# A change to a kernel

A Trainium2 kernel in raw Bass. Each change is traced through the code before it is run; then its result is given, and at the end why.

## The inputs

From the reference program:

~~~python
kernel_name = 'mk_flamingo_gated_d1_seqx_r2_d109e3'
~~~

The reference program's inputs, by name, type and shape:

~~~text
x: float32 [8, 512, 2048]
ctx_4096: float32 [8, 512, 2048]
mask_Bx1x4096_ff1: float32 [8, 1, 2048]
g_xattn: float32 [1]
g_ffn: float32 [1]
L0_xattn_Wq: float32 [256, 512]
L0_xattn_bq: float32 [256]
L0_xattn_Wk: float32 [256, 512]
L0_xattn_bk: float32 [256]
L0_xattn_Wv: float32 [256, 512]
L0_xattn_bv: float32 [256]
L0_xattn_Wo: float32 [512, 256]
L0_xattn_bo: float32 [512]
L0_ffn_W_res: float32 [16, 2048]
L0_ffn_W_pre: float32 [4, 2048]
L0_ffn_W_post: float32 [4, 2048]
L0_ffn_H_res_base: float32 [4, 4]
L0_ffn_H_pre_base: float32 [4]
L0_ffn_H_post_base: float32 [4]
L0_ffn_gate: float32 [1]
L0_ffn_W_branch: float32 [512, 512]
~~~

## The kernel

This version passes the check below. Parts that the changes do not touch are left out, as marked.

~~~python
from contextlib import ExitStack
import concourse.bass as bass
from concourse import mybir
F32 = mybir.dt.float32
BF16 = mybir.dt.bfloat16
ALU = mybir.AluOpType
ACT = mybir.ActivationFunctionType
AX = mybir.AxisListType
P = 128
B, D, S = 8, 512, 2048
W = 128
HEADS, DH = 8, 32
# ... lines 13 to 17 left out
NC = S // CH
WPC = CH // W
UPC = WPC * ET
UNITS = NC * UPC
NG = B * NC
NU = B * UNITS
# ... lines 24 to 27 left out
N = 4
# ... lines 29 to 32 left out
RETURN = 25
# ... lines 34 to 43 left out
HI_CTX_AT, LOW_CTX_AT = [0, 0, 1, 1], [1, 2, 2, 3]
T_AT, LOGITS_AT, SELECT_AT = [3, 3, 4, 4], 5, 9
SQUARES_AT = [3, 3, 4, 4]
STAT_AT = UPC + SQUARES_AT[-1]
SOFTMAX_AT = UPC + SELECT_AT + 1
SINK_AT = SOFTMAX_AT + 5
SINK = [(it, it + 1) for it in range(1, RETURN, 2)] + [(RETURN, None), (None, None)]
SINK += [(it, it + 1) for it in range(RETURN + 1, ITERS, 2)]
COEF_AT = SINK_AT + len(SINK)
RETURN_AT = SINK_AT + SINK.index((RETURN, None))
BESIDE = dict(load=-8, first=-6, xpre=-5, pre=-3, branch_0=0, branch_1=1, out_0=-1, out_1=0,
              stream_1=0, stream_2=1, y=2, stream_3=4, pair_1=5, pair_2=6, pair_3=7, store_0=5, store_1=8)
BEHIND = dict(load=-5, first=-3, xpre=-3, pre=-2, branch_0=-1, branch_1=-1, out_0=-1, out_1=0,
              stream_1=0, stream_2=1, y=2, stream_3=3, pair_1=3, pair_2=4, pair_3=5, store_0=4, store_1=6)
LAST_BESIDE = B - 3
TILE_AT = {(f, t): UNITS * (f + 1) + 54 + UPC * t for f in range(LAST_BESIDE + 1) for t in range(DT)}
TILE_AT.update({(B - 2, t): NU + SINK_AT - 1 + 6 * t for t in range(DT)})
TILE_AT.update({(B - 1, t): NU + SINK_AT + len(SINK) + 1 + 6 * t for t in range(DT)})
assert COEF_AT < 54
LAST = TILE_AT[B - 1, DT - 1] + UPC
XS = DT * 4
XSN = 4
def chunk_step(g):
    return g // UPC, g % UPC
def at_step(g, lead, table):
    return [((g - r) // UPC - lead, i) for i, r in enumerate(table)
            if (g - r) % UPC == 0 and 0 <= (g - r) // UPC - lead < NG]
def ffn_at(g, e, width=1):
    f = (g - e) // UNITS - 1
    return [f] if (g - e) % UNITS == 0 and 0 <= f < B else []
def tiles_at(g, part):
    return [(f, t) for (f, t), at in TILE_AT.items()
            if g == at + (BESIDE if f <= LAST_BESIDE else BEHIND)[part]]
def sink_at(g):
    for f in range(B):
        n = g - UNITS * (f + 1) - SINK_AT
        if 0 <= n < len(SINK):
            return f, SINK[n]
    return None, (None, None)
def stat_steps(b):
    if b == 1:
        return [p - 1 for p in range(XS)]
    return [UNITS * (b - 1) + UPC * (p // 4 - 2) + (1, 3, 4, 5)[p % 4] for p in range(XS)]
STAT_PIECES = {}
for _b in range(1, B):
    for _p, _g in enumerate(stat_steps(_b)):
        STAT_PIECES.setdefault(_g, []).append((_b, _p))
# ... lines 91 to 104 stand in the diff
BANKED = [x for g in range(FIRST, LAST) for x in banked_at(g)]
PLACE = {x: n for n, x in enumerate(BANKED)}
def bcast(ap, axis, n):
    ap = ap.unsqueeze(axis)
    shape = list(ap.shape)
    shape[axis] = n
    return ap.broadcast_to(shape)
class Chain:
    def __init__(self, eng, sem):
        self.eng, self.sem, self.n = eng, sem, 0
    def link(self, ins):
        self.n += 1
        ins.then_inc(self.sem, 1)
        self.eng.wait_ge(self.sem, self.n)
def program(nc, x, ctx4, mask_bc, mask_t, gates, wq_t, bq, wk_t, bk, wv_t, bv, wo_t, bo, wf_t, base,
            w_branch, ident, stack_i, eye4, out):
    with ExitStack() as ctx:
        def sb(name, shape, dt=F32):
            return ctx.enter_context(nc.sbuf_tensor(name, shape, dt))
        def ps(name):
            return ctx.enter_context(nc.psum_tensor(name, [P, 512], F32))
        def sem(name):
            return ctx.enter_context(nc.semaphore(name))
        x1c = sb("x1c", [P, DT, CH])
        x1t = [sb("x1t_even", [P, S]), sb("x1t_odd", [P, S])]
        x1d = nc.dram_tensor("x1_dram", [B, D, S], F32)
        xs = sb("xs", [P, XSN, 512])
        xc = sb("xc", [P, DT, CH])
        ctx_raw = sb("ctx_raw", [P, DT, CH])
        ctx_hl = sb("ctx_hl", [P, 2, DT, CH], BF16)
        x_hl = sb("x_hl", [P, 2, 2, DT, CH], BF16)
        q_hl = sb("q_hl", [P, 2, ET, CH], BF16)
        k_hl = sb("k_hl", [P, 2, ET, CH], BF16)
        q_st = sb("q_st", [P, 2, ET, HPT, CH], BF16)
        k_st = sb("k_st", [P, 2, ET, HPT, CH], BF16)
        v_t = sb("v_t", [P, 2, WPC, E])
        probs = sb("probs", [P, 2, HPT * W])
        o_sb = sb("o_sb", [P, 2, ET, CH])
        g_sb = sb("g_sb", [P, 2, CH])
        maskbc = sb("maskbc", [P, NC, CH])
        neg_rows = sb("neg_rows", [NG, CH], BF16)
        key_bias = sb("key_bias", [P, B, S // W])
        wq = sb("wq", [P, 2, DT, E], BF16)
# ... lines 148 to 195 left out
        pre = sb("pre", [P, 3, DT, N])
# ... lines 197 to 202 left out
        mask_rows = otile[0][0:NG, 0, :]
# ... lines 204 to 302 left out
        def _(sp):
# ... lines 304 to 316 left out
            def store_x1(H):
                for i in range(2):
                    sp.wait_ge(x1_added[i], 16 * (H + 1))
                sp.dma_start(x1dr[H // NC, :, :, cols(H)], x1c[:]).then_inc(x1_stored, 16)
# ... lines 321 to 332 left out
            def stack(G, dst, blocks):
                for r, (src, part) in enumerate(blocks):
                    for h in range(HPT):
                        sp.dma_start(dst[r * DH:(r + 1) * DH, G % 2, :, h, :],
                                     src[h * DH:(h + 1) * DH, part, :, :]).then_inc(stack_loaded[G % 2], 16)
# ... lines 338 to 358 left out
            for g in range(FIRST, LAST):
                G, r = chunk_step(g)
                b, u = divmod(g, UNITS)
                if r == 0 and 1 <= G + 2 < NG:
                    sp.wait_ge(x_split, DT * (G + 2))
                    load_xc(G + 2)
                if r == 2 and 0 <= G - 2 < NG:
# ... lines 366 to 368 left out
                for f, t in tiles_at(g, "load"):
                    load_x1t(f, t)
                if r == 3 and 0 <= G + 1 < NG:
                    sp.wait_ge(qk_ready, 4 * (G + 1) + 2)
                    stack(G + 1, q_st, ((q_hl, 0), (q_hl, 1), (q_hl, 0)))
                if r == 5 and 0 <= G + 1 < NG:
# ... lines 375 to 380 left out
                if r == 6 and 1 <= G + 2 < NG:
                    sp.wait_ge(ctx_split, G + 2)
                    load_ctx(G + 2)
                if r == 7 and NC <= G + 4 and G + 3 < NG:
# ... lines 385 to 387 left out
                for done, t in tiles_at(g, "store_0"):
                    store(done, t, 0)
                for done, t in tiles_at(g, "store_1"):
# ... lines 391 to 394 left out
        def _(pool):
# ... lines 396 to 400 left out
            def split_ctx(G, t):
                pool.wait_ge(ctx_hi, DT * G + t + 1)
                ins = nc.gpsimd.tensor_tensor(ctx_hl[:, 1, t, :], ctx_raw[:, t, :], ctx_hl[:, 0, t, :], ALU.subtract)
                if t == DT - 1:
                    ins.then_inc(ctx_split, 1)
            def low_gelu(G, et):
                pool.wait_ge(gelu_hi, ET * G + et + 1)
                nc.gpsimd.tensor_tensor(o_part(G, et, 1), g_sb[:, et, :], o_part(G, et, 0), ALU.subtract
                                        ).then_inc(gelu_done, 1)
            def add_x(G, h):
                pool.wait_ge(wo_read, DT * G + 2 * h + 2)
                if G:
                    pool.wait_ge(x1_added[h], 16 * G)
                b = G // NC
                pool.dma_start(x1c[:, 2 * h:2 * h + 2, :], xr[b, :, 2 * h:2 * h + 2, cols(G)],
                               accum_op=ALU.add).then_inc(x1_added[h], 16)
# ... lines 417 to 432 left out
            def stat_b(f, part):
                r = rb[:, f % 3]
                if part == 0:
# ... lines 436 to 447 left out
                elif part == 1:
                    pool.wait_ge(rs_req, 2 * f + 1)
                    pool.wait_ge(rs_done, 4 * f + 2)
                    newton(r[:, 3, :], r[:, 2, :], r[:, 0, :], r[:, 1, :])
                    cp.link(nc.gpsimd.tensor_tensor(r[:, 6, :], r[:, 7, :], r[:, 3, :], ALU.mult))
                    cp.link(nc.gpsimd.tensor_tensor(r[:, 4, :], r[:, 3, :], r[:, 3, :], ALU.mult))
                    cp.link(nc.gpsimd.tensor_tensor(r[:, 4, :], r[:, 4, :], r[:, 8, :], ALU.mult))
                    nc.gpsimd.tensor_scalar(r[:, 4, :], r[:, 4, :], RMS_EPS, None, ALU.add).then_inc(rs_req, 1)
                else:
                    pool.wait_ge(rs_req, 2 * f + 2)
                    pool.wait_ge(rs_done, 4 * f + 4)
                    newton(r[:, 5, :], r[:, 2, :], r[:, 4, :], r[:, 1, :])
                    nc.gpsimd.tensor_tensor(r[:, 5, :], r[:, 5, :], r[:, 3, :], ALU.mult).then_inc(rb_ready, 1)
            def scale(f, it, half):
                pool.wait_ge(scale_made, HALVES * f + 2 * (it - 1) + half)
                v = bcast(sa[:], 3, N) if half else bcast(sv[:], 2, N)
                nc.gpsimd.tensor_tensor(kp[:], ke[:], v, ALU.mult).then_inc(kp_made, 1)
            def scale_at(f, its, part):
                it, half = its[part // 2], part % 2
                if (it, half) in SCALED and f < B - 1:
                    scale(f, it, half)
            def coefficients(f):
                pool.wait_ge(scale_made, HALVES * (f + 1))
                flat = kp[:].rearrange("p t i j -> p t (i j)")
                cp.link(nc.gpsimd.tensor_tensor(kp[:], kp[:], bcast(sv[:], 2, N), ALU.mult))
                cp.link(nc.gpsimd.tensor_scalar(flat, flat, gt[:, 2:3], None, ALU.mult))
                cp.link(nc.gpsimd.tensor_tensor(flat, flat, bcast(eye_g[:], 1, DT), ALU.add))
                cp.link(nc.gpsimd.tensor_scalar(flat, flat, gt[:, 1:2], None, ALU.mult))
                cp.link(nc.gpsimd.tensor_tensor(rows2[:], kp[:, :, :, 0:2], kp[:, :, :, 2:4], ALU.add))
                cp.link(nc.gpsimd.tensor_tensor(rows1[:], rows2[:, :, :, 0], rows2[:, :, :, 1], ALU.add))
                cp.link(nc.gpsimd.tensor_tensor(flat, flat, bcast(rb[:, f % 3, 3, :], 2, N * N), ALU.mult))
                nc.gpsimd.tensor_tensor(ccon[:, f % 2], rows1[:], bcast(rb[:, f % 3, 6, :], 2, N), ALU.mult
                                        ).then_inc(coef_ready, 1)
                nc.gpsimd.tensor_tensor(cmat[:, f % 2].rearrange("p t i j -> p t (i j)"), flat,
                                        bcast(eye_sb[:], 1, DT), ALU.add).then_inc(coef_ready, 1)
            pool.memset(q_st[ROWS:ROWS + 1], 1.0).then_inc(zeroed, 1)
            pool.wait_ge(zeroed, 1)
            variance(0)
            xstat(0)
            for g in range(FIRST, LAST):
                G, r = chunk_step(g)
                b, u = divmod(g, UNITS)
                f, its = sink_at(g)
# ... lines 491 to 496 stand in the diff
                    xstat(b + 1)
# ... lines 498 to 518 stand in the diff
            def bank_free(what):
                n = PLACE[what]
                if n < RING:
                    return
                kind, c, i = BANKED[n - RING]
                if kind == "q":
                    pe.wait_ge(qk_ready, 4 * c + i + 1)
                elif kind == "k":
                    pe.wait_ge(qk_ready, 4 * c + 2 + i + 1)
                elif kind == "v":
                    pe.wait_ge(v_ready, 2 * c + i + 1)
                elif kind == "o":
                    pe.wait_ge(wo_read, DT * c + i + 1)
                elif kind == "t":
                    pe.wait_ge(t_copied, LG * c + i + 1)
                elif kind == "lg":
                    pe.wait_ge(lg_copied, c + 1)
                elif kind == "sel":
                    pe.wait_ge(sel_read, c + 1)
                elif kind == "pre":
                    pe.wait_ge(xt_copied, DT * c + i + 1)
                else:
                    pe.wait_ge(csum_read, 1)
            def project_x(what):
                kind, G, i = what
                w = {"q": wq, "k": wk}[kind]
                if i == 0 and kind == "q":
                    pe.wait_ge(x_split, DT * (G + 1))
                if G == 0 and i == 0:
                    pe.wait_ge(w_split, 1 if kind == "q" else 2)
                for t in range(DT):
                    for a, m in PARTS:
                        ins = nc.tensor.matmul(bank(what)[:], w[:, a, t, i * P:(i + 1) * P], x_hl[:, G % 2, m, t, :],
                                               start=(t == 0 and a + m == 0), stop=(t == DT - 1 and a == 1))
                ins.then_inc(bank_full, 1)
            def project_ctx(what):
                kind, G, i = what
                if i == 0:
                    pe.wait_ge(ctx_split, G + 1)
                if G == 0 and i == 0:
                    pe.wait_ge(w_split, 3)
                for j in range(2):
                    win = slice((2 * i + j) * W, (2 * i + j + 1) * W)
# ... lines 562 to 585 left out
            def transpose_x(what):
                kind, H, j = what
                if j == 0:
                    for h in range(2):
                        pe.wait_ge(x1_added[h], 16 * (H + 1))
                if H == 0 and j == 0:
# ... lines 592 to 595 left out
            def logits(what):
                kind, H, i = what
                pe.wait_ge(t_copied, LG * (H + 1))
                for j in range(LG):
                    ins = nc.tensor.matmul(bank(what)[j * NL:(j + 1) * NL, :], wf[:, LG * (H % NC) + j, :], xt[:, j, :],
                                           start=True, stop=True)
                ins.then_inc(bank_full, 1)
            def select(what, part):
                kind, f, i = what
                if part == 0:
                    pe.wait_ge(lg_copied, NC * (f + 1))
                for t in (2 * part, 2 * part + 1):
# ... lines 608 to 610 left out
                if part:
# ... lines 612 to 618 left out
            def scores(k):
                G, w, et = place(k)
                if k % UPC == 0:
                    pe.wait_ge(stack_loaded[G % 2], STACKED * (G // 2 + 1))
                if k == 0:
                    pe.wait_ge(zeroed, 1)
                if k:
                    pe.wait_ge(max_done, k)
                win = slice(w * W, (w + 1) * W)
                for h in range(HPT):
                    ins = nc.tensor.matmul(s_ps[:, h * W:(h + 1) * W], q_st[0:ROWS + 1, G % 2, et, h, win],
                                           k_st[0:ROWS + 1, G % 2, et, h, win], start=True, stop=True)
                ins.then_inc(s_full, 1)
            def scores_t(k):
                G, w, et = place(k)
                if k:
                    pe.wait_ge(exp_done, k)
                pe.wait_ge(max_done, k + 1)
                win = slice(w * W, (w + 1) * W)
                for h in range(HPT):
                    part = st_ps[:, h * W:(h + 1) * W]
                    nc.tensor.matmul(part, k_st[0:ROWS, G % 2, et, h, win], q_st[0:ROWS, G % 2, et, h, win],
                                     start=True, stop=False)
                    ins = nc.tensor.matmul(part, negm[:, k % 2, h:h + 1].broadcast_to([P, P]), id_bf[:],
                                           start=False, stop=True)
                ins.then_inc(st_full, 1)
            def values(k):
                G, w, et = place(k)
                pe.wait_ge(exp_done, k + 1)
                if k % UPC == 0:
                    pe.wait_ge(v_ready, 2 * G + 2)
                if k:
                    pe.wait_ge(o_done, k)
                for h in range(HPT):
                    rows = slice(h * DH, (h + 1) * DH)
                    nc.tensor.matmul(av_ps[rows, 0:W], v_t[:, G % 2, w, et * P + h * DH:et * P + (h + 1) * DH],
                                     probs[:, k % 2, h * W:(h + 1) * W], start=True, stop=True)
                for h in range(HPT):
                    rows = slice(h * DH, (h + 1) * DH)
                    ins = nc.tensor.matmul(av_ps[rows, W:2 * W], ones[:, 0:DH],
                                           probs[:, k % 2, h * W:(h + 1) * W], start=True, stop=True)
                ins.then_inc(av_full, 1)
            def branch(f, t, part):
                if part == 0:
                    pe.wait_ge(xt_copied, DT * f + t + 1)
                    if f or t:
                        pe.wait_ge(y_read, DT * f + t)
                for j in (2 * part, 2 * part + 1):
                    ins = nc.tensor.matmul(f1[:], xpt[:, j * P:(j + 1) * P], wb[:, j, :],
                                           start=(j == 0), stop=(j == C // P - 1))
                if part:
                    ins.then_inc(y_full, 1)
# ... lines 671 to 676 stand in the diff
                        bank_free(what)
                    if what[0] in "qk":
                        project_x(what)
                    elif what[0] == "v":
                        project_ctx(what)
                    elif what[0] == "o":
                        output(what)
                    elif what[0] == "t":
                        transpose_x(what)
                    elif what[0] == "lg":
                        logits(what)
                    elif what[0] == "sel":
                        select(what, 1)
                    elif what[0] == "pre":
# ... lines 691 to 706 stand in the diff
                for f in ffn_at(g, UPC + SELECT_AT - 1):
                    bank_free(("sel", f, 0))
                    select(("sel", f, 0), 0)
        @block.scalar
        def _(act):
            def hi_ctx(G, t):
                if t == 0:
                    act.wait_ge(ctx_loaded, 16 * (G + 1))
                    if G:
                        act.wait_ge(bank_full, PLACE["v", G - 1, 1] + 1)
                nc.scalar.activation(ctx_hl[:, 0, t, :], ctx_raw[:, t, :], ACT.Copy).then_inc(ctx_hi, 1)
            def norm_x(G, t):
                if t == 0:
                    act.wait_ge(xc_loaded, 16 * (G + 1))
                    act.wait_ge(xstat_ready, G // NC + 1)
                nc.scalar.activation(xc[:, t, :], xc[:, t, :], ACT.Identity, bias=ra[:, 4, t:t + 1],
                                     scale=ra[:, 2, t:t + 1]).then_inc(x_norm, 1)
            def hi_x(G, t):
                act.wait_ge(x_norm, DT * G + t + 1)
                if t == 0 and G >= 2:
                    act.wait_ge(bank_full, PLACE["k", G - 2, 1] + 1)
                nc.scalar.activation(x_hl[:, G % 2, 0, t, :], xc[:, t, :], ACT.Copy).then_inc(x_hi, 1)
            def xstat(b):
                act.wait_ge(var_ready, b + 1)
                nc.scalar.activation(ra[:, 1, :], ra[:, 0, :], ACT.Ln).then_inc(rs_act, 1)
                act.wait_ge(rs_act, 2 * b + 1)
                nc.scalar.activation(ra[:, 3, :], ra[:, 1, :], ACT.Exp, scale=-0.5).then_inc(rs_act, 1)
            def read_qk(what):
                kind, G, i = what
                act.wait_ge(bank_full, PLACE[what] + 1)
                if i == 0 and kind == "q" and G:
                    act.wait_ge(stack_loaded[(G - 1) % 2], STACKED * ((G - 1) // 2 + 1))
                dst, bias = {"q": (q_hl, bq_sb), "k": (k_hl, bk_sb)}[kind]
                nc.scalar.activation(dst[:, 0, i, :], bank(what)[:], ACT.Identity, bias=bias[:, i:i + 1]
                                     ).then_inc(qk_hi, 1)
            def read_v(what):
                kind, G, i = what
                act.wait_ge(bank_full, PLACE[what] + 1)
                if i == 0 and G >= 2:
                    act.wait_ge(av_full, UPC * (G - 1))
                nc.scalar.activation(v_t[:, G % 2, 2 * i:2 * i + 2, :].rearrange("p w e -> p (w e)"), bank(what)[:],
                                     ACT.Copy).then_inc(v_ready, 1)
            def exp_scores(k):
# ... lines 750 to 757 left out
            def inverse_den(k):
                act.wait_ge(av_full, k + 1)
                if k >= 2:
                    act.wait_ge(o_done, k - 1)
                nc.scalar.activation(lnden[:, k % 2, :], av_ps[:, W:2 * W], ACT.Ln).then_inc(ln_done, 1)
                act.wait_ge(ln_done, k + 1)
                nc.scalar.activation(rden[:, k % 2, :], lnden[:, k % 2, :], ACT.Exp, scale=-1.0
                                     ).then_inc(rden_done, 1)
# ... lines 766 to 778 left out
            def copy_t(what):
                kind, H, j = what
                act.wait_ge(bank_full, PLACE[what] + 1)
                if j == 0 and H:
                    act.wait_ge(bank_full, PLACE["lg", H - 1, 0] + 1)
                nc.scalar.activation(xt[:, j, :], bank(what)[:], ACT.Copy).then_inc(t_copied, 1)
            def square_x1(H, t):
                f, w = divmod(H, NC)
                n = DT * H + t
                act.wait_ge(x1_added[t // 2], 16 * (H + 1))
# ... lines 789 to 792 left out
            def copy_lg(what):
                kind, H, i = what
                act.wait_ge(bank_full, PLACE[what] + 1)
                if H >= NC and H % NC == 0:
                    act.wait_ge(bank_full, PLACE["sel", H // NC - 1, 0] + 1)
                nc.scalar.activation(lgs[:, H % NC, :], bank(what)[:], ACT.Copy).then_inc(lg_copied, 1)
# ... lines 799 to 804 left out
            def answer(f, n):
                act.wait_ge(small_req, SMALL * f + n + 1)
                if n == 0:
                    nc.scalar.activation(soft[:], soft[:], ACT.Exp)
                if n in (0, 2, 4, 6):
                    ins = nc.scalar.activation(ke[:], zl[:], ACT.Exp)
                elif n in (1, 3):
                    ins = nc.scalar.activation(sln[:], ssum[:], ACT.Ln)
                else:
                    nc.scalar.activation(sln_a[:], sa[:].rearrange("p t i -> p (t i)"), ACT.Ln)
                    ins = nc.scalar.activation(sln[:], sv[:].rearrange("p t i -> p (t i)"), ACT.Ln)
                ins.then_inc(small_done, 1)
            def first_products(f, t):
# ... lines 818 to 821 left out
                if n:
                    f0, t0 = divmod(n - 1, DT)
                    act.wait_ge(bank_full, PLACE["pre", f0, t0] + 1)
                nc.scalar.activation(xpre[:], x1t[n % 2][:, 0:C], ACT.Identity, bias=rb[:, f % 3, 6, t:t + 1],
                                     scale=pre[:, f % 3, t, 0:1]).then_inc(xp_first, 1)
            def copy_pre(what):
                kind, f, t = what
                act.wait_ge(bank_full, PLACE[what] + 1)
                if f or t:
                    act.wait_ge(y_full, DT * f + t)
                nc.scalar.activation(xpt[:], bank(what)[:], ACT.Copy).then_inc(xt_copied, 1)
            def first_out(f, t, pair):
                n = DT * f + t
                if t == 0 and pair == 0:
                    act.wait_ge(coef_ready, 2 * f + 2)
                if n >= 2 and pair == 0:
                    act.wait_ge(out_stored[n % 2], 32 * (n // 2))
                for i in range(2 * pair, 2 * pair + 2):
                    nc.scalar.activation(otile[n % 2][:, i, :], x1t[n % 2][:, 0:C], ACT.Identity,
                                         bias=ccon[:, f % 2, t, i:i + 1],
                                         scale=cmat[:, f % 2, t, i, 0:1]).then_inc(acc_ready, 1)
            def w_parts(i, dst, loaded):
                if i < 3:
                    act.wait_ge(loaded, 16)
                else:
                    act.wait_ge(wo_scaled, 1)
                nc.scalar.activation(dst[:, 0].rearrange("p t e -> p (t e)"), w_raw[i], ACT.Copy).then_inc(w_hi, 1)
            w_parts(0, wq, wq_loaded)
            w_parts(1, wk, wk_loaded)
            act.wait_ge(small_loaded, 16 * len(SMALL_LOADS))
            nc.scalar.activation(gt[:, 0:2], gate_sb[:, 0:2], ACT.Tanh).then_inc(gates_act, 1)
            nc.scalar.activation(gt[:, 4:5], gate_sb[:, 2:3], ACT.Exp, scale=-1.0).then_inc(gates_act, 1)
            nc.scalar.preload_act_table_set("natural_log_exp_and_others")
            nc.scalar.activation(id_bf[:], id_sb[:], ACT.Copy).then_inc(consts_ready, 1)
            xstat(0)
            for g in range(FIRST, LAST):
                G, r = chunk_step(g)
                b, u = divmod(g, UNITS)
                if 0 <= g - 1 < NU:
                    exp_scores(g - 1)
                if 0 <= G - 1 < NG and r == 3:
                    hi_gelu(G - 1)
                for H, t in at_step(g, -1, HI_CTX_AT):
                    hi_ctx(H, t)
# ... lines 866 to 871 stand in the diff
                    for done, t in tiles_at(g, f"out_{pair}"):
                        first_out(done, t, pair)
                made = banked_at(g)
                for n, what in enumerate(made):
                    if what[0] in "qk":
                        read_qk(what)
                    elif what[0] == "v":
                        read_v(what)
                    elif what[0] == "t":
                        copy_t(what)
                    elif what[0] == "lg":
# ... lines 883 to 892 stand in the diff
                    w_parts(2, wv, wv_loaded)
                if g == -2:
                    w_parts(3, wo, wo_loaded)
                if 0 <= G - 1 < NG and r == 2:
                    gelu(G - 1)
                if g >= 0 and u == 15 and b + 1 < B:
                    xstat(b + 1)
# ... lines 900 to 911 stand in the diff
            cf = Chain(dve, dve_ffn)
            def stat_piece(b, p):
                q = XS * b + p
                dve.wait_ge(xs_loaded[q % XSN], 16 * (q // XSN + 1))
                if b and p == 0:
                    dve.wait_ge(mv_a_ready, b)
                nc.vector.bn_stats(bn_a[:, p // 4, p % 4, :], xs[:, q % XSN, :]).then_inc(xs_taken, 1)
            def variance(b):
                dve.wait_ge(xs_taken, XS * (b + 1))
                nc.vector.memset(spare[:, 0:1], 0.0)
                for t in range(DT):
                    ins = nc.vector.bn_aggr(mv_a[:, t, :], bn_a[:, t].rearrange("p j s -> p (j s)"))
                ins.then_inc(mv_a_ready, 1)
            def low_qk(what):
                kind, G, i = what
                m = 4 * G + 2 * "qk".index(kind) + i
                dve.wait_ge(qk_hi, m + 1)
                dst, bias = {"q": (q_hl, bq_sb), "k": (k_hl, bk_sb)}[kind]
                nc.vector.scalar_tensor_tensor(out=dst[:, 1, i, :], in0=bank(what)[:], scalar=bias[:, i:i + 1],
                                               in1=dst[:, 0, i, :], op0=ALU.add, op1=ALU.subtract
                                               ).then_inc(qk_ready, 1)
            def mask_parts():
                dve.wait_ge(masks_loaded, 32)
                nc.vector.tensor_scalar(key_bias[:], maskt, 0.0, NEG * SCALE, ALU.is_le, ALU.mult
                                        ).then_inc(bias_ready, 1)
                nc.vector.tensor_scalar(neg_rows[:], mask_rows, 0.0, NEG, ALU.is_le, ALU.mult
                                        ).then_inc(negrow_ready, 1)
            def maximum(k):
                dve.wait_ge(s_full, k + 1)
                if k >= 2:
                    dve.wait_ge(st_full, k - 1)
                nc.vector.tensor_reduce(negm[:, k % 2, :], s_ps[:].rearrange("p (h j) -> p h j", h=HPT),
                                        AX.X, ALU.max, negate=True).then_inc(max_done, 1)
            def divide(k):
                G, w, et = place(k)
                dve.wait_ge(rden_done, k + 1)
                if k % UPC == 0 and G >= 2:
                    dve.wait_ge(bank_full, PLACE["o", G - 2, DT - 1] + 1)
                nc.vector.tensor_tensor(o_sb[:, G % 2, et, w * W:(w + 1) * W], av_ps[:, 0:W], rden[:, k % 2, :],
                                        ALU.mult).then_inc(o_done, 1)
            def read_wo(what):
                kind, G, t = what
                dve.wait_ge(bank_full, PLACE[what] + 1)
# ... lines 955 to 981 left out
            def logits(f):
                what = ("sel", f, 0)
                dve.wait_ge(bank_full, PLACE[what] + 1)
                dve.wait_ge(rs_req, 2 * f + 1)
                for t in range(DT):
                    ins = nc.vector.scalar_tensor_tensor(out=logit[:, t, :], in0=csum[:],
                                                         scalar=rb[:, f % 3, 7, t:t + 1],
                                                         in1=bank(what)[:, t * NL:(t + 1) * NL],
                                                         op0=ALU.mult, op1=ALU.add)
                ins.then_inc(sel_read, 1)
            def softmax_first(f):
# ... lines 993 to 1007 left out
            def softmax_last(f):
# ... lines 1009 to 1013 left out
                nc.vector.tensor_tensor(pre[:, f % 3], soft[:, :, 0, :], bcast(rb[:, f % 3, 3, :], 2, N), ALU.mult
                                        ).then_inc(pre_ready, 1)
                cf.link(nc.vector.tensor_scalar(post[:, f % 3], soft[:, :, 1, :], gt[:, 1:2], None, ALU.mult))
            def columns_first(f):
# ... lines 1018 to 1021 left out
            def columns_sum(f):
                answered()
                ask(nc.vector.tensor_reduce(s_t, kcol, AX.X, ALU.add))
            def columns_last(f):
                answered()
                ask(nc.vector.tensor_tensor(zcol, zcol, over_j(l_t), ALU.subtract))
            def return_scales(f):
                answered()
                cf.link(nc.vector.tensor_tensor(zl[:], zl[:], over_i(l_t), ALU.add))
                ask(nc.vector.tensor_tensor(zl[:], zl[:], over_j(la_t), ALU.add))
# ... lines 1032 to 1050 left out
            def half_at(f, its, part):
                it, half = its[part // 2], part % 2
                if it is not None:
                    half_iteration(f, it, half)
            def make_xpre(f, t, half):
# ... lines 1056 to 1058 left out
                for n in (1, 2) if half == 0 else (3,):
                    ins = nc.vector.scalar_tensor_tensor(out=xpre[:], in0=x1[:, n * C:(n + 1) * C],
                                                         scalar=pre[:, f % 3, t, n:n + 1], in1=xpre[:],
# ... lines 1062 to 1081 left out
                    dve.wait_ge(y_full, n + 1)
                else:
                    dve.wait_ge(acc_ready, N * (n + 1))
                for i in (2 * half, 2 * half + 1):
                    ins = nc.vector.scalar_tensor_tensor(out=otile[n % 2][:, i, :], in0=f1[:],
                                                         scalar=post[:, f % 3, t, i:i + 1], in1=otile[n % 2][:, i, :],
                                                         op0=ALU.mult, op1=ALU.add)
                if half:
                    ins.then_inc(y_read, 1)
                    dve.wait_ge(y_read, n + 1)
            def output_parts(g, half):
                for j in range(1, N):
                    for done, t in tiles_at(g, f"stream_{j}"):
                        add_stream(done, t, j, half)
                for done, t in tiles_at(g, "y"):
                    add_y(done, t, half)
                for j in range(1, N):
                    for done, t in tiles_at(g, f"pair_{j}"):
                        add_stream(done, t, j, 2 + half)
                for done, t in tiles_at(g, "xpre"):
                    make_xpre(done, t, half)
            def low_w(i, dst):
                dve.wait_ge(w_hi, i + 1)
                nc.vector.tensor_tensor(dst[:, 1].rearrange("p t e -> p (t e)"), w_raw[i],
                                        dst[:, 0].rearrange("p t e -> p (t e)"), ALU.subtract).then_inc(w_split, 1)
            nc.vector.memset(ones[:], 1.0).then_inc(consts_ready, 1)
            for p in range(XS):
                stat_piece(0, p)
                if p == 7:
                    low_w(0, wq)
                if p == 11:
                    low_w(1, wk)
            variance(0)
            dve.wait_ge(gates_act, 2)
            cs.link(nc.vector.tensor_scalar(gt[:, 5:6], gt[:, 4:5], 1.0, None, ALU.add))
            cs.link(nc.vector.reciprocal(gt[:, 2:3], gt[:, 5:6]))
            cs.link(nc.vector.tensor_scalar(gt[:, 3:4], gt[:, 2:3], -1.0, 1.0, ALU.mult, ALU.add))
            cs.link(nc.vector.tensor_scalar(eye_g[:], eye_sb[:], gt[:, 3:4], None, ALU.mult))
            cs.link(nc.vector.tensor_scalar(bo_sb[:], bo_sb[:], gt[:, 0:1], None, ALU.mult))
            for g in range(FIRST, LAST):
                G, r = chunk_step(g)
                b, u = divmod(g, UNITS)
                f, its = sink_at(g)
# ... lines 1125 to 1141 stand in the diff
                    stat_piece(*later)
                if g >= 0 and u == 14 and b + 1 < B:
                    variance(b + 1)
                if g == FIRST + UPC + 3:
                    low_w(2, wv)
                if g == -3:
                    dve.wait_ge(wo_loaded, 16)
                    nc.vector.tensor_scalar(w_raw[3], w_raw[3], gt[:, 0:1], None, ALU.mult).then_inc(wo_scaled, 1)
                if g == -2:
                    low_w(3, wo)
                if g == -1:
                    what = ("csum", 0, 0)
# ... lines 1154 to 1166 stand in the diff
           L0_ffn_H_res_base, L0_ffn_H_pre_base, L0_ffn_H_post_base, L0_ffn_gate, L0_ffn_W_branch):
    import numpy as np
    import concourse.bacc as _bacc
    from concourse import mybir as _mybir
    from concourse.bass_utils import run_bass_kernel_spmd as _run
    A = np.asarray
    def rows(v):
        return np.broadcast_to(A(v).reshape(1, -1), (P, A(v).size))
    mask = A(mask_Bx1x4096_ff1)[:, 0, :]
    pad = np.zeros((NL - N * N - 2 * N, S), np.float32)
    ordered = [
        A(x), A(ctx_4096), mask, mask.reshape(B, S // W, W).transpose(0, 2, 1),
        np.concatenate([rows(g_xattn), rows(g_ffn), rows(L0_ffn_gate)], axis=1),
        A(L0_xattn_Wq).T, A(L0_xattn_bq).reshape(ET, P).T, A(L0_xattn_Wk).T, A(L0_xattn_bk).reshape(ET, P).T,
        A(L0_xattn_Wv).T, A(L0_xattn_bv).reshape(ET, P).T, A(L0_xattn_Wo).T, A(L0_xattn_bo).reshape(DT, P).T,
        np.concatenate([A(L0_ffn_W_res), A(L0_ffn_W_pre), A(L0_ffn_W_post), pad], axis=0).T,
        np.concatenate([rows(L0_ffn_H_res_base), rows(L0_ffn_H_pre_base), rows(L0_ffn_H_post_base),
                        np.zeros((P, NL - N * N - 2 * N), np.float32)], axis=1),
        A(L0_ffn_W_branch), np.eye(P, dtype=np.float32), np.tile(np.eye(NL, dtype=np.float32), (4, 1)),
        rows(np.eye(N, dtype=np.float32)),
    ]
    nc = _bacc.Bacc("TRN2", target_bir_lowering=False, num_devices=1, dynamic_dma_scratch_size=4096)
    arrays, args = {}, []
    for i, a in enumerate(ordered):
        a = np.ascontiguousarray(a)
        arrays[f"in_{i}_dram"] = a
        args.append(nc.dram_tensor(f"in_{i}_dram", a.shape, _mybir.dt.from_np(a.dtype), kind="ExternalInput").ap())
    for i, (shape, dtype) in enumerate(_OUTS):
        dt = _mybir.dt.from_np(np.dtype(dtype))
        args.append(nc.dram_tensor(f"out_{i}_dram", shape, dt, kind="ExternalOutput").ap())
    program(nc, *args)
    r = _run(nc, [arrays], core_ids=[0])
    return tuple(r.results[0][f"out_{i}_dram"] for i in range(len(_OUTS)))[0]
~~~

## The check

Each version is built for the chip and then run in the instruction-level simulator with its race detector on. The run must end, and the outputs must be finite and agree with the reference within bounds. A version can fail by a data race, a semaphore race, a deadlock, NaN or inf, wrong values, a read of memory that it has not written, or a refusal by the build. The simulator fills memory that was never written with NaN and refuses most reads of bytes that still belong to an earlier tile.

## Change 1, to the kernel above

~~~diff
--- before.py
+++ after.py
@@ -91,14 +91,14 @@
 def banked_at(g):
     G, r = chunk_step(g)
     made = [("sel", f, 0) for f in ffn_at(g, UPC + SELECT_AT)]
-    made += [("t", H, j) for H, j in at_step(g, 2, T_AT)]
-    made += [("lg", H, 0) for H, j in at_step(g, 2, [LOGITS_AT])]
-    made += [("pre", f, t) for f, t in tiles_at(g, "pre")]
     if 0 <= G + 1 < NG:
         made += {0: [("q", G + 1, 0)], 1: [("q", G + 1, 1)], 2: [("k", G + 1, 0)], 3: [("k", G + 1, 1)],
                  4: [("v", G + 1, 0)], 7: [("v", G + 1, 1)]}.get(r, [])
     if 0 <= G - 1 < NG and r in (5, 6):
         made += [("o", G - 1, 2 * (r - 5)), ("o", G - 1, 2 * (r - 5) + 1)]
+    made += [("t", H, j) for H, j in at_step(g, 2, T_AT)]
+    made += [("lg", H, 0) for H, j in at_step(g, 2, [LOGITS_AT])]
+    made += [("pre", f, t) for f, t in tiles_at(g, "pre")]
     if g == -1:
         made.append(("csum", 0, 0))
     return made
@@ -491,6 +491,16 @@
                 scale_at(f, its, 0)
                 for ready in ffn_at(g, COEF_AT):
                     coefficients(ready)
+                scale_at(f, its, 1)
+                low = at_step(g, -1, LOW_CTX_AT)
+                for H, t in low[:1]:
+                    split_ctx(H, t)
+                if 0 <= G - 1 < NG and r == 4:
+                    low_gelu(G - 1, 0)
+                if 0 <= G - 1 < NG and r == 7:
+                    add_x(G - 1, 0)
+                if 0 <= G - 2 < NG and r == 0:
+                    add_x(G - 2, 1)
                 if g >= 0 and u == 15 and b + 1 < B:
                     variance(b + 1)
                 if g >= 0 and u == 16 and b + 1 < B:
@@ -498,21 +508,14 @@
                 for part in range(3):
                     for ready in ffn_at(g, STAT_AT + 1 + part):
                         stat_b(ready, part)
-                scale_at(f, its, 1)
-                for H, t in at_step(g, -1, LOW_CTX_AT):
+                scale_at(f, its, 2)
+                for H, t in low[1:]:
                     split_ctx(H, t)
-                if 0 <= G - 1 < NG and r == 4:
-                    low_gelu(G - 1, 0)
-                scale_at(f, its, 2)
                 if 0 <= G - 1 < NG and r == 4:
                     low_gelu(G - 1, 1)
                 for H, t in at_step(g, -2, LOW_X_AT):
                     split_x(H, t)
                 scale_at(f, its, 3)
-                if 0 <= G - 1 < NG and r == 7:
-                    add_x(G - 1, 0)
-                if 0 <= G - 2 < NG and r == 0:
-                    add_x(G - 2, 1)
         @block.tensor
         def _(pe):
             PARTS = ((0, 0), (0, 1), (1, 0))
@@ -671,6 +674,8 @@
             for g in range(FIRST, LAST):
                 if 0 <= g - 1 < NU:
                     scores_t(g - 1)
+                if 0 <= g - 2 < NU:
+                    values(g - 2)
                 made = banked_at(g)
                 for n, what in enumerate(made):
                     if what[0] != "sel":
@@ -691,16 +696,10 @@
                         transpose_pre(what)
                     else:
                         sum_w(what)
-                    if n == 0:
-                        if 0 <= g + 1 < NU:
-                            scores(g + 1)
-                        if 0 <= g - 2 < NU:
-                            values(g - 2)
-                if not made:
-                    if 0 <= g + 1 < NU:
+                    if n == 0 and 0 <= g + 1 < NU:
                         scores(g + 1)
-                    if 0 <= g - 2 < NU:
-                        values(g - 2)
+                if not made and 0 <= g + 1 < NU:
+                    scores(g + 1)
                 for part in range(2):
                     for f, t in tiles_at(g, f"branch_{part}"):
                         branch(f, t, part)
@@ -866,6 +865,14 @@
                 for H, t in at_step(g, -2, HI_X_AT):
                     norm_x(H, t)
                     hi_x(H, t)
+                if 0 <= g - 2 < NU:
+                    inverse_den(g - 2)
+                for n in range(5):
+                    for ready in ffn_at(g, SOFTMAX_AT + n):
+                        answer(ready, n)
+                for n in range(2):
+                    for ready in ffn_at(g, RETURN_AT + n):
+                        answer(ready, 5 + n)
                 for done, t in tiles_at(g, "first"):
                     first_products(done, t)
                 for pair in range(2):
@@ -883,10 +890,6 @@
                         copy_lg(what)
                     elif what[0] == "pre":
                         copy_pre(what)
-                    if n == 0 and 0 <= g - 2 < NU:
-                        inverse_den(g - 2)
-                if not made and 0 <= g - 2 < NU:
-                    inverse_den(g - 2)
                 for H, t in at_step(g, 2, SQUARES_AT):
                     square_x1(H, t)
                 if g == FIRST + UPC + 3:
@@ -900,12 +903,6 @@
                 for n in range(2):
                     for ready in ffn_at(g, STAT_AT + 1 + n):
                         inverse_roots(ready, n)
-                for n in range(5):
-                    for ready in ffn_at(g, SOFTMAX_AT + n):
-                        answer(ready, n)
-                for n in range(2):
-                    for ready in ffn_at(g, RETURN_AT + n):
-                        answer(ready, 5 + n)
         @block.vector
         def _(dve):
             cs = Chain(dve, dve_setup)
@@ -1125,17 +1122,24 @@
                 if 0 <= g < NU:
                     maximum(g)
                 half_at(f, its, 0)
-                if 0 <= g - 3 < NU:
-                    divide(g - 3)
+                output_parts(g, 0)
+                half_at(f, its, 1)
                 for what in banked_at(g - 1):
                     if what[0] in "qk":
                         low_qk(what)
                     elif what[0] == "o":
                         read_wo(what)
-                half_at(f, its, 1)
-                output_parts(g, 0)
+                for ready in ffn_at(g, SOFTMAX_AT):
+                    logits(ready)
+                for n, part in enumerate((softmax_first, softmax_last, columns_first, columns_sum, columns_last)):
+                    for ready in ffn_at(g, SOFTMAX_AT + n):
+                        part(ready)
+                for ready in ffn_at(g, RETURN_AT + 1):
+                    return_scales(ready)
                 half_at(f, its, 2)
                 output_parts(g, 1)
+                if 0 <= g - 2 < NU:
+                    divide(g - 2)
                 if g == -6:
                     mask_parts()
                 for later in STAT_PIECES.get(g, []):
@@ -1154,13 +1158,6 @@
                     dve.wait_ge(bank_full, PLACE[what] + 1)
                     nc.vector.tensor_copy(csum[:], bank(what)[:, 0:NL]).then_inc(csum_read, 1)
                 half_at(f, its, 3)
-                for ready in ffn_at(g, SOFTMAX_AT):
-                    logits(ready)
-                for n, part in enumerate((softmax_first, softmax_last, columns_first, columns_sum, columns_last)):
-                    for ready in ffn_at(g, SOFTMAX_AT + n):
-                        part(ready)
-                for ready in ffn_at(g, RETURN_AT + 1):
-                    return_scales(ready)
 _OUTS = [((B, D, S), "float32")]
 def kernel(x, ctx_4096, mask_Bx1x4096_ff1, g_xattn, g_ffn, L0_xattn_Wq, L0_xattn_bq, L0_xattn_Wk, L0_xattn_bk,
            L0_xattn_Wv, L0_xattn_bv, L0_xattn_Wo, L0_xattn_bo, L0_ffn_W_res, L0_ffn_W_pre, L0_ffn_W_post,
~~~

### Trace

1. Hunks, in diff order.
 - `banked_at`: the "t", "lg" and "pre" entries move behind q/k/v/o. This alters `BANKED`, `PLACE` and the ring banks.
 - GpSimd loop: `scale_at` 1, the first `split_ctx`, `low_gelu(.,0)` and `add_x` move around `variance`, `xstat` and `stat_b`, and `scale_at` 2 moves ahead of the other `split_ctx` calls (ctx_hl, o_part, x1c, kp).
 - PE loop: `values(g-2)` now runs right after `scores_t` (av_ps, probs). `scores(g+1)` stays after the first banked item.
 - ACT loop: `inverse_den(g-2)` and all `answer` calls move ahead of `first_products`, `first_out` and the bank reads (lnden, rden, ke, soft, small_req, small_done).
 - DVE loop: `divide(g-3)` becomes `divide(g-2)`, placed after `output_parts(g, 1)`. `output_parts(g, 0)` moves ahead of `low_qk`/`read_wo`. The softmax and return parts move from the end of the step to just after `low_qk`/`read_wo`.

2. Constants. `(2 * i + j) * W` for i, j in 0..1 gives four windows, so WPC=4. HEADS*DH=256 gives ET=2, so UPC=8; x is 512 deep, so DT=4. NC=4, UNITS=32, NU=256. SOFTMAX_AT=8+9+1=18 and SINK_AT=23.

3. Does the new ring order let PE wait on itself? `RING` is left out. A full steady chunk is q0 | q1 | k0 | k1 t0 t1 pre | v0 t2 t3 | o0 o1 lg | o2 o3 | v1. All users take the number from `PLACE`, and `bank_free` looks up the reader of `BANKED[n - RING]` by kind. "sel" stays first in its step, so the early `select(("sel", f, 0), 0)` at the end of the previous step still takes the next place. If the ring is four banks, pre waits for k0 (`qk_ready`, DVE at the same g), o3 waits for o0 (made one step earlier, read by DVE at this g), and lg waits for t2, which ACT read a step earlier. No entry waits for a DVE reader one step later. Nothing hangs here provided DVE reaches its reads.

4. `values(g-2)` at the top of PE step g. It waits for `exp_done` at k+1=g-1, given by `exp_scores(g-2)` in ACT step g-1, and for `o_done` at g-2, given by `divide(g-3)`, which now sits in DVE step g-1. That divide needs `rden_done` at g-2 from `inverse_den(g-3)` in ACT step g-1, which needs `values(g-3)` in PE step g-1. For g=2, k=0 waits on no divide; for g=257, k=255 needs divide(254) at DVE step 256. The chain always descends.

5. Can av_ps be overwritten while read? `divide(k)` waits `rden_done` at k+1, after the ACT read behind `ln_done`; `values(k)` waits `o_done` at k. Both readers finish before the next write. rden[k % 2] is rewritten only after `act.wait_ge(o_done, k - 1)`, meaning divide(k-2) is complete. o_sb is reused behind `PLACE["o", G - 2, DT - 1]`, banked at step 8G-2, before divide(8G) at step 8G+2. These remain ordered.

6. GpSimd. `add_x(G-1,0)` waits `wo_read` at DT*G'+2, with its o banks made at r=5, read by DVE at r=6, and the call at r=7. `add_x(G-2,1)` at r=0 needs the r=6 banks, read by DVE at r=7. `low_gelu` keeps `pool.wait_ge(gelu_hi, ...)`, and `split_ctx` keeps `ctx_hi`. The two `low` slices cover the whole list in order, so `ctx_split` still comes after t=3.

7. ACT against DVE: does an `answer` now precede something DVE needs before it asks? `answer(f, n)` opens with `act.wait_ge(small_req, SMALL * f + n + 1)`. The printed functions match by type: `columns_sum` asks a sum, answered by Ln (n=3); `columns_last` asks zcol, answered by Exp (n=4). The five parts at SOFTMAX_AT+n therefore line up with answers 0..4. The `softmax_last` lines that would hold request 1 are left out, but answer 1 is a Ln of ssum, a sum that depends on ke from answer 0.

8. Where does DVE's `output_parts(g, 0)` need the same step of ACT? In BESIDE, first=-6 and xpre=-5, one step apart. In BEHIND, `first=-3, xpre=-3`: the same step. `first_products` writes xpre and increments `xp_first`; `make_xpre(f, t, 0)` uses `in1=xpre[:]`, so it must follow. Its waiting lines are left out, but without such a wait the read would be unordered.

9. BEHIND applies to f=6 and 7. TILE_AT[6, t] = 256+23-1+6t = 278, 284, 290, 296, so first and xpre fall at g=275, 281, 287, 293. The answers of f=7 fall at 32*8+18+n = 274, 275, 276, 277, 278. They meet at g=275: `first_products(6, 0)` and `answer(7, 1)` on ACT, `make_xpre(6, 0, 0)` and `softmax_last(7)` on DVE.

10. Step 275 by hand after the change.
 - ACT: `inverse_den(273)` is out of range. `answer(7, 1)` waits for request 1 of f=7. `first_products(6, 0)` stands behind it in the same instruction stream.
 - DVE: maximum is out of range. `output_parts(275, 0)` reaches `make_xpre(6, 0, 0)` and waits for the xpre that ACT has not yet made. `softmax_last(7)`, with request 1, stands behind it.
 Each waits on an instruction that the other has queued later.

11. Does anything else release it? Could request 1 already be counted at DVE step 274? Of f=7, step 274 runs only `logits(7)` and `softmax_first(7)`, and `softmax_last` opens the next stage. `half_at(f, its, 0)` at 275 gives n=275-256-23=-4 for f=7; for f=6, n=28, beyond a SINK list whose uses end before the next head's softmax. Neither supplies it. Before the change ACT ran `first_products` first, answers last, so DVE got xpre and then asked; the cycle is new.

12. Remaining meetings. The return answers are at 256+35=291 and 292 (SINK index 12), which miss 287 and 293. At g=278, `stream_1` half 0 uses the pair from `out_0` at 277. For f≤5, xpre comes a step after first. So the loop advances to 275 and stops there.

13. Weighing: steps 3 to 6 show no unordered access on the printed lines. Step 10 is a wait cycle fixed by program order on every schedule. The forecast is a hang near the end, between ACT's `answer(7, 1)` and DVE's `make_xpre(6, 0, 0)`. The remaining doubt is in the left-out wait lines of `make_xpre` and `softmax_last`.

Verdict before the run: it deadlocks (chance of passing: 6 in 100).

### Result

The version deadlocked.

~~~text
DeadlockException: Deadlock detected!
simulate(): machine quiescent with 25 timeline(s) still parked — deadlock:
  core 0 I-1636: parked on SemWait { wait: SyncWait { sync_type: semaphore, id: 179, ant_name: Some("out_ready"), wait_mode: sem_ge_imm, wait_value: Some(48), wait_reg: None }, receive_overhead_ns: 0 }
  core 0 I-16707: parked on SemWait { wait: SyncWait { sync_type: semaphore, id: 173, ant_name: Some("xpre_ready"), wait_mode: sem_ge_imm, wait_value: Some(25), wait_reg: None }, receive_overhead_ns: 29 }
  core 0 I-21549: parked on SemWait { wait: SyncWait { sync_type: semaphore, id: 170, ant_name: Some("small_req"), wait_mode: sem_ge_imm, wait_value: Some(51), wait_reg: None }, receive_overhead_ns: 8 }
  core 0 I-27791: parked on SemWait { wait: SyncWait { sync_type: semaphore, id: 172, ant_name: Some("xp_first"), wait_mode: sem_ge_imm, wait_value: Some(25), wait_reg: None }, receive_overhead_ns: 7 }
[cut]
~~~

## Trying a fix

Step 10 found it. `small_req` at 51 is ACT in `answer(7, 1)` (SMALL is 7); `xp_first` at 25 is DVE in `make_xpre(6, 0, 0)`. `xpre_ready` 25 is likely downstream; the message is cut. ACT needs `first_products` ahead of `answer`, leaving both DVE moves intact.

~~~diff
--- before.py
+++ after.py
@@ -866,4 +866,6 @@
                     norm_x(H, t)
                     hi_x(H, t)
+                for done, t in tiles_at(g, "first"):
+                    first_products(done, t)
                 if 0 <= g - 2 < NU:
                     inverse_den(g - 2)
@@ -874,6 +876,4 @@
                     for ready in ffn_at(g, RETURN_AT + n):
                         answer(ready, 5 + n)
-                for done, t in tiles_at(g, "first"):
-                    first_products(done, t)
                 for pair in range(2):
                     for done, t in tiles_at(g, f"out_{pair}"):
~~~

At step 275 ACT makes `xpre` before it waits for request 1, so DVE passes `make_xpre` and then asks. `first_products` again precedes `inverse_den`, as before the change, and no count moves. At 278 `answer(7, 4)` precedes `first_out(6, 0, 1)`; the same meeting at offset 22 was passed for earlier heads. The remaining risk is a fault in the tail that the hang hid, or a left-out wait; both look small. Chance of passing: 88 in 100.

The patched version passed the check.

The run confirms that with `first_products` ahead of `answer` the loop ends and the check passes; the patched version was not run on a chip. The patch cures the fault and gives up only the placing of `inverse_den` and the answers ahead of `first_products`; they stay ahead of `first_out` and the bank reads. Another place to mend would be DVE, with `output_parts(g, 0)` behind the softmax parts. That `xpre_ready` follows was a guess at left-out lines.

## Why change 1 failed

The deciding rule comes from the code: both streams block in program order, so of two engines that wait on each other at least one must issue what the other needs before its own wait. Before change 1 both took xpre first and the request second; the change turned only ACT's order round, as DVE still ran `output_parts(g, 0)` before `softmax_last`. A chip would hang too, as the Trainium skill's "Debugging Trainium Hangs" lists unsatisfiable semaphore waits as a cause.

The trace in hindsight. The forecast was right, and step 10 decided it with the exact pair of calls. The message settles the doubts of steps 8 and 13: the left-out lines of `make_xpre` do wait on `xp_first`, and the request that `answer(7, 1)` needs had not arrived.

Step 3 rested on a guessed ring of four banks. Step 11's "beyond a SINK list" rested on the unseen `ITERS`: the printed assert only keeps len(SINK) below 31, which does not exclude n=28. The parked wait shows that no such request came. The no-race finding of steps 3 to 6 gets support from the patched version, which keeps those moves and passed; that says nothing about a chip.

To carry over. When blocks that wait on another engine are reordered within one engine's loop, list for each step the requests and answers on both queues, and check that waits and program order close no cycle: two engines must not each wait before issuing what the other is waiting for, and the same holds for a longer ring of engines. Include the tail steps, where a second schedule table such as `BEHIND` makes two stages fall in the same step.
